# A change to a kernel

A Trainium2 kernel in raw Bass. Each change is traced through the code before it is run; then its result is given, and at the end why.

## The inputs

From the reference program:

~~~python
kernel_name = 'mk_decoder_postln_d1_seqx_r8_675d49'
~~~

The reference program's inputs, by name, type and shape:

~~~text
x: float32 [4, 256, 256]
itok_BxS_13_99985: int32 [4, 256]
ctx_2048: float32 [4, 256, 256]
L0_attn_q_proj: float32 [256, 256]
L0_attn_k_proj: float32 [256, 256]
L0_attn_v_proj: float32 [256, 256]
L0_attn_o_proj: float32 [256, 256]
L0_ffn_Wr: float32 [256, 4]
L0_ffn_br: float32 [4]
L0_ffn_Wg: float32 [4, 256, 1024]
L0_ffn_Wu: float32 [4, 256, 1024]
L0_ffn_Wd: float32 [4, 1024, 256]
~~~

## The kernel

This version passes the check below. Parts that the changes do not touch are left out, as marked.

~~~python
from contextlib import ExitStack
import numpy as np
import concourse.bass as bass
import concourse.mybir as mybir
F32, F16, BF16, I32 = mybir.dt.float32, mybir.dt.float16, mybir.dt.bfloat16, mybir.dt.int32
ALU, ACT, AX = mybir.AluOpType, mybir.ActivationFunctionType, mybir.AxisListType
P = 128
B, S, D = 4, 256, 256
H, DK = 16, 16
E, F = 4, 1024
T = B * S
NT = T // P
TB = S // P
NK = D // P
NF = F // P
NS = NT + E - 1
G = 4
NG = H // G
PAIRS = H // 2
# ... lines 20 to 25 stand in the diff
EPS = 1e-5
NEG = -3.0e38
PAD_TOKEN = 4096.0
NOWHERE = 8192.0
# ... lines 30 to 35 left out
CH = 1024
NCTX = E * NK * D // CH
EW = 2 * NK * F + NF * D
# ... lines 39 to 44 left out
def build(nc, x_tok, xT, ids, wqkvT, woT, ctxT, Wr, br, Wf, out):
    ctx = ExitStack()
    with ctx:
        def sb(name, shape, dt):
            return ctx.enter_context(nc.sbuf_tensor(name, shape, dt))
        def sem(name):
            return ctx.enter_context(nc.semaphore(name))
        wf_hi = sb("wf_hi", [P, E * EW], F16)
        wf_lo = sb("wf_lo", [P, E * EW], F16)
        ring = sb("ring", [P, RING * CH], F32)
        xT_hi = sb("xT_hi", [P, NK * T], F16)
        xT_lo = sb("xT_lo", [P, NK * T], F16)
        ctx_hi, ctx_lo = xT_hi, xT_lo
        X1 = sb("X1", [P, NT, ROW], F32)
        identF = sb("identF", [P, P], F32)
        identH = sb("identH", [P, P], F16)
        identB = sb("identB", [P, P], BF16)
        before = sb("before", [P, P], F16)
        ones = sb("ones", [P, P], F16)
        maskS = sb("maskS", [P, G, P], BF16)
        maskT = sb("maskT", [P, G, P], BF16)
# ... lines 66 to 101 left out
        mv = sb("mv", [P, 2, 2], F32)
# ... lines 103 to 107 left out
        def carve(shape, dt):
            n = int(np.prod(shape))
            size = n * (4 if dt in (F32, I32) else 2)
            a = arena[:, at[0] // 4:(at[0] + size) // 4]
            at[0] += size
            assert at[0] <= ARENA, at[0]
            if dt != F32:
                a = a.bitcast(dt)
            names = "abcd"[:len(shape)]
            return a.rearrange(f"p ({' '.join(names)}) -> p {' '.join(names)}", **dict(zip(names, shape)))
        wqkv_hi = carve([NK, 3 * D], F16)
        wqkv_lo = carve([NK, 3 * D], F16)
        wo_hi = carve([NK, D], F16)
        wo_lo = carve([NK, D], F16)
        QT = [carve([H, S], F16) for _ in range(2)]
        KT = [carve([PAIRS, S], F16) for _ in range(2)]
        tail = E * EW - (H + PAIRS) * S
        QT.append(wf_hi[:, tail:tail + H * S].rearrange("p (h t) -> p h t", h=H))
# ... lines 126 to 137 stand in the diff
        mT = carve([S], F16)
        at[0] = 0
        XS = carve([NS, ROW], F32)
        X2 = carve([NS, ROW], F32)
        a_hi = [carve([NK, P], F16) for _ in range(2)]
        a_lo = [carve([NK, P], F16) for _ in range(2)]
        sg = carve([F], F32)
        hh = carve([F], F32)
        h_hi = carve([NF, P], F16)
        h_lo = carve([NF, P], F16)
        x2T = carve([NK, P], F32)
        xrow = carve([D], F32)
        res = [carve([D], F32) for _ in range(2)]
        fin = [carve([D], F32) for _ in range(2)]
        late = [carve([CH], F32) for _ in range(LATE)]
        ps = ctx.enter_context(nc.psum_tensor("ps", [P, 8, 512], F32))
        def ps16(k, rows=slice(0, P)):
            return ps[rows, k, :].bitcast(F16)
        sorted2 = nc.dram_tensor("sorted2", [NS * P, ROW], F32, kind="Internal").ap()
        sorted3 = nc.dram_tensor("sorted3", [NR3, ROW], F32, kind="Internal").ap()
        in_ids, in_wo, in_xtok, in_r = (sem(n) for n in ("in_ids", "in_wo", "in_xtok", "in_r"))
        in_wqkv = [sem(f"in_wqkv{k}") for k in range(NK)]
        in_xT = [sem(f"in_xT{b}") for b in range(B)]
        in_ch = [sem(f"in_ch{r}") for r in range(RING)]
        in_late = [sem(f"in_late{r}") for r in range(LATE)]
        const_z, const_r, const_s, const_m, const_q2, fillrow = (sem(n) for n in (
            "const_z", "const_r", "const_s", "const_m", "const_q2", "fillrow"))
        filled = sem("filled")
        w_hi, w_lo, x_hi, x_lo, c_hi, c_lo = (sem(n) for n in ("w_hi", "w_lo", "x_hi", "x_lo", "c_hi", "c_lo"))
        proj_qk, proj_v, qkv_hi, qkv_lo = (sem(n) for n in ("proj_qk", "proj_v", "qkv_hi", "qkv_lo"))
# ... lines 168 to 175 stand in the diff
        oh_rdy, cnt_rdy, cnt_sb, pos_rdy, tile_rdy = (sem(n) for n in ("oh_rdy", "cnt_rdy", "cnt_sb", "pos_rdy", "tile_rdy"))
        scat2, scat3 = sem("scat2"), sem("scat3")
        scat_out = [sem(f"scat_out{i}") for i in range(2)]
        ld2 = [sem(f"ld2_{i}") for i in range(NS)]
        ld3 = [sem(f"ld3_{i}") for i in range(PEEL + 2)]
        a2T, a2hi, a2lo, z_rdy, sg2, h2, h2T, h2hi, h2lo, y2, r2, bn2, mv2, rs2, x2_rdy, x2T_rdy, x2T_sb, lg_rdy = (
# ... lines 182 to 188 stand in the diff
                             "r3", "bn3", "mv3", "ve3", "xrow_rdy", "rs3", "f3"))
        def bank_qk(tt):
            return (0, 2, 3, 5)[tt] if tt < 2 * TB else 0
# ... lines 192 to 197 stand in the diff
            return 2 * TB + step // 2 if step % 2 == 0 and 2 * TB + step // 2 < NT else None
        def projected_at(step):
            return 2 * TB + (step + 1) // 2 if step % 2 == 1 and 2 * TB + (step + 1) // 2 < NT else None
        def chunk_dst(c, hi):
            if c < NCTX:
                return (ctx_hi if hi else ctx_lo)[:, c * CH:(c + 1) * CH]
            c -= NCTX
            return (wf_hi if hi else wf_lo)[:, c * CH:(c + 1) * CH]
# ... lines 206 to 223 left out
        def _(sp):
            sp.dma_start(ids_sb[:, :], ids).then_inc(in_ids, 16)
            sp.dma_start(xT_st[:, :, 0:S], xT[:, :, 0:S]).then_inc(in_xT[0], 16)
            for k in range(NK):
                sp.dma_start(wqkv_st[:, k], wqkvT[:, k]).then_inc(in_wqkv[k], 16)
            for b in range(1, B):
                sp.dma_start(xT_st[:, :, b * S:(b + 1) * S], xT[:, :, b * S:(b + 1) * S]).then_inc(in_xT[b], 16)
# ... lines 231 to 235 left out
            for scratch, rows in ((sorted2, NS * P), (sorted3, NR3)):
                sp.dma_start(scratch.rearrange("(n p) d -> p n d", p=P),
                             fill[:, :].unsqueeze(1).to_broadcast([P, rows // P, ROW])).then_inc(filled, 16)
            def load(n):
                if n < RING:
                    if n * CH < NK * T:
                        sp.wait_ge(x_lo, B)
                    else:
                        sp.wait_ge(w_lo, NK + 1)
                elif n >= NCH - LATE:
                    sp.wait_ge(res1, NT)
# ... lines 247 to 249 left out
                src = (ctxT[:, c * CH:(c + 1) * CH] if c < NCTX else
                       Wf[:, (c - NCTX) * CH:(c - NCTX + 1) * CH])
                dst, arrived, _ = staged(n)
                sp.dma_start(dst, src).then_inc(arrived, 16)
            def max_rows(b):
                sp.wait_ge(mT_done, b + 1)
                for par in range(2):
                    row = par * SLOT + 3 * DK
                    sp.dma_start(QT[b % 3][row:row + 1, par::2, :],
                                 mT[par * PAIRS:(par + 1) * PAIRS, :]).then_inc(m_row, 16)
# ... lines 260 to 270 left out
            sp.wait_ge(scat2, 16 * NT)
# ... lines 272 to 283 left out
        def _(pool):
            g = nc.gpsimd
            links = [0]
            def link(ins):
                links[0] += 1
                ins.then_inc(link_g, 1)
                pool.wait_ge(link_g, links[0])
# ... lines 291 to 301 left out
            link(g.memset(before[:, :].bitcast(F32), 0.0))
# ... lines 303 to 306 left out
            for j in range(2):
                g.memset(Qs[j][:, :, 3, :], 0.0)
                g.memset(Ks[j][:, :, 3, :], 0.0)
            link(g.affine_select(out=identH[:, :], in_=identH[:, :], compare_op=ALU.not_equal, fill=1.0,
                                 base=0, pattern=[[-1, P]], channel_multiplier=1))
            for j in range(2):
# ... lines 313 to 319 stand in the diff
            g.affine_select(out=maskS[:, :, :], in_=maskS[:, :, :], compare_op=ALU.is_ge, fill=NEG,
                            base=0, pattern=[[0, G], [-1, P]], channel_multiplier=1).then_inc(const_m, 1)
            g.memset(identF[:, :], 0.0)
            link(g.memset(maskT[:, :, :].bitcast(F32), 0.0))
            g.affine_select(out=identF[:, :], in_=identF[:, :], compare_op=ALU.not_equal, fill=1.0,
                            base=0, pattern=[[-1, P]], channel_multiplier=1)
            g.affine_select(out=maskT[:, :, :], in_=maskT[:, :, :], compare_op=ALU.is_ge, fill=NEG,
                            base=0, pattern=[[0, G], [1, P]], channel_multiplier=-1).then_inc(const_m, 1)
            pool.wait_ge(const_m, 2)
            link(g.memset(QT[2][SLOT:P, 0::2, :].bitcast(F32), 0.0))
            g.memset(QT[2][0:SLOT, 1::2, :].bitcast(F32), 0.0).then_inc(const_q2, 1)
            link(g.memset(QT[1][SLOT:P, 0::2, :].bitcast(F32), 0.0))
            g.memset(QT[1][0:SLOT, 1::2, :].bitcast(F32), 0.0).then_inc(const_q2, 1)
            pool.wait_ge(const_q2, 2)
            link(g.memset(fill[:, :], 0.0))
# ... lines 335 to 337 left out
            link(g.iota(X1[:, :, D], pattern=[[P, NT]], base=0, channel_multiplier=1,
                        allow_small_or_imprecise_dtypes=True))
            def inv_std(var, n, out_sem):
                link(g.tensor_scalar(veps[:, 0:n], var, EPS, None, ALU.add))
                g.tensor_tensor(rstd[:, 0:n], veps[:, 0:n], minus_half[:, 0:n], ALU.pow).then_inc(out_sem, 1)
            def scatter2(b):
                for j in range(TB):
                    tt = TB * b + j
                    pool.wait_ge(x1_rdy, tt + 1)
# ... lines 347 to 370 stand in the diff
            pool.wait_ge(mv1, NT)
            inv_std(mv[:, :, 1], TB, rs1)
            scatter2(B - 1)
            for i in range(NS):
                pool.wait_ge(mv2, i + 1)
                link(g.tensor_scalar(veps[:, i % 2:i % 2 + 1], mv[:, i % 2, 1:2], EPS, None, ALU.add))
                g.tensor_tensor(rstd[:, i % 2:i % 2 + 1], veps[:, i % 2:i % 2 + 1], minus_half[:, 0:1],
                                ALU.pow).then_inc(rs2, 1)
            for part, (first, last) in enumerate(PARTS):
                pool.wait_ge(pos_rdy, part + 2)
# ... lines 381 to 385 left out
            def back(i, p):
                pool.wait_ge(mv3, i + 1)
                g.tensor_scalar(veps[:, p:p + 1], mv[:, p, 1:2], EPS, None, ALU.add).then_inc(ve3, 1)
# ... lines 389 to 399 left out
        def _(act):
            a = nc.scalar
            def split_hi(n):
                src, arrived, value = staged(n)
                act.wait_ge(arrived, value)
                if ORDER[n] < NCTX:
                    act.wait_ge(proj_v, NT)
                a.activation(chunk_dst(ORDER[n], True), src, ACT.Copy, scale=W_SCALE).then_inc(c_hi, 1)
            def x_split(b):
                act.wait_ge(in_xT[b], 16)
                a.activation(xTv_hi[:, :, b * S:(b + 1) * S], xT_st[:, :, b * S:(b + 1) * S],
                             ACT.Copy).then_inc(x_hi, 1)
            def proj_hi(tt):
# ... lines 413 to 419 left out
                qk = ps[:, bank_qk(tt), :].rearrange("p (s h c) -> p s h c", s=2, h=H)
                rep = [P, H, 2, DK]
                a.activation(Ks[j][:, :, 0:3:2, :], qk[:, 1].unsqueeze(2).to_broadcast(rep), ACT.Copy,
                             scale=1 / W_SCALE).then_inc(qkv_hi, 1)
# ... lines 424 to 430 stand in the diff
                b, j = divmod(tt, TB)
                act.wait_ge(qT_rdy, tt + 1)
                a.activation(QT[b % 3][SLOT:P, 1::2, j * P:(j + 1) * P],
                             ps16(bank_qT(tt), slice(SLOT, P)).rearrange("p (h t) -> p h t", h=PAIRS),
                             ACT.Copy).then_inc(q_odd, 1)
            x_split(0)
            for k in range(NK):
                act.wait_ge(in_wqkv[k], 16)
                a.activation(wqkv_hi[:, k], wqkv_st[:, k], ACT.Copy, scale=W_SCALE).then_inc(w_hi, 1)
            x_split(1)
            def exps(b, g):
                n = NG * b + g
# ... lines 443 to 459 stand in the diff
                    act.wait_ge(wo_rdy, TB * b)
                a.activation(OT_hi, ps[:, 7, :].rearrange("p (j k t) -> p j k t", j=TB, k=NK),
                             ACT.Copy).then_inc(oT_hi, 1)
# ... lines 463 to 471 left out
            x_split(3)
            act.wait_ge(in_wo, 16)
            a.activation(wo_hi, wo_st, ACT.Copy, scale=W_SCALE).then_inc(w_hi, 1)
# ... lines 475 to 482 stand in the diff
                if stacked_at(step) is not None:
                    q_odds(stacked_at(step))
                if step >= 1 and n < ATT_CHUNKS:
                    split_hi(n)
# ... lines 487 to 492 stand in the diff
                act.wait_ge(lg_sb, part + 1)
                a.activation(ex[:, first:last, :], lg[:, first:last, :], ACT.Exp).then_inc(ex_rdy, 1)
            while n < NCH - LAST:
                split_hi(n)
                n += 1
            for s in range(NS + 6):
# ... lines 499 to 501 left out
                if s < NS:
# ... lines 503 to 505 left out
                    a.activation(a_hi[s % 2], ps[:, 0, 0:D].rearrange("p (k t) -> p k t", k=NK),
                                 ACT.Copy).then_inc(a2hi, 1)
                i = s - 1
                if 0 <= i < NS:
# ... lines 510 to 512 left out
                    a.activation(sg[:, 0:D], ps[:, 2, 0:D], ACT.Silu, scale=1 / W_SCALE).then_inc(sg2, 1)
                i = s - 2
                if 0 <= i < NS:
# ... lines 516 to 518 left out
                    a.activation(h_hi[:, 0:NK], ps[:, 3, 0:D].rearrange("p (k t) -> p k t", k=NK),
                                 ACT.Copy).then_inc(h2hi, 1)
                i = s - 5
                if 0 <= i < NS:
# ... lines 523 to 525 left out
                    a.activation(x2T, ps[:, 5, 0:D].rearrange("p (k t) -> p k t", k=NK),
                                 ACT.Copy).then_inc(x2T_sb, 1)
                for part, (_, last) in enumerate(PARTS[:-1]):
# ... lines 529 to 531 left out
            def x_row(i):
                act.wait_ge(a3T, i)
                a.activation(xrow, XS[:, bass.ds(i, 1), 0:D].rearrange("p o d -> p (o d)"),
                             ACT.Copy).then_inc(xrow_rdy, 1)
            def x_hi3(i, p):
# ... lines 537 to 539 left out
                a.activation(a_hi[p], ps[:, 6, 0:D].rearrange("p (k t) -> p k t", k=NK), ACT.Copy).then_inc(a3hi, 1)
            def silu(i, half):
# ... lines 542 to 544 left out
                a.activation(sg[:, half * 512:(half + 1) * 512], ps[:, 2 * half, :], ACT.Silu,
                             scale=1 / W_SCALE).then_inc(sg3, 1)
            def h_hi3(i):
# ... lines 548 to 550 left out
                a.activation(h_hi, ps[:, 4:6, :].rearrange("p c (k t) -> p (c k) t", t=P),
                             ACT.Copy).then_inc(h3hi, 1)
# ... lines 553 to 570 left out
            for c in range(2):
                act.wait_ge(endT, c + 1)
                a.activation(h_hi[:, 4 * c:4 * c + 4], ps[:, 4 + c, :].rearrange("p (k t) -> p k t", t=P),
                             ACT.Copy).then_inc(end_hi, 1)
        @block.vector
        def _(dve):
            v = nc.vector
            links = [0]
            def link(ins):
                links[0] += 1
                ins.then_inc(link_v, 1)
                dve.wait_ge(link_v, links[0])
            def split_lo(n):
                dve.wait_ge(c_hi, n + 1)
                v.scalar_tensor_tensor(out=chunk_dst(ORDER[n], False), in0=staged(n)[0], scalar=W_SCALE,
                                       in1=chunk_dst(ORDER[n], True), op0=ALU.mult,
                                       op1=ALU.subtract).then_inc(c_lo, 1)
# ... lines 588 to 605 left out
            def slots():
# ... lines 607 to 614 left out
                v.tensor_copy(pos_i[:, 0:NT], pos[:, 0:NT]).then_inc(pos_rdy, 1)
            def logits(part):
# ... lines 617 to 625 left out
                v.tensor_tensor(lg[:, r, :], lg[:, r, :], top[:, r].unsqueeze(2).to_broadcast([P, n, E]),
                                ALU.subtract).then_inc(lg_sb, 1)
            def top_expert(part):
# ... lines 629 to 637 left out
                v.tensor_tensor(oh[:, r, :], ohf[:, r, :], valid[:, r].unsqueeze(2).to_broadcast([P, n, E]),
                                ALU.mult).then_inc(oh_rdy, 1)
            def top_weight(part):
# ... lines 641 to 645 left out
                v.tensor_scalar(X2[:, r, D + 1], top[:, r], 1 / W_SCALE, None, ALU.mult).then_inc(w_rdy, 1)
            def places(part):
# ... lines 648 to 650 left out
                dve.wait_ge(scat2, 16 * NT)
                v.tensor_copy(cnt[:, :, r], ps[:, PART_BANK[part], 256:256 + n * E].rearrange("p (i e) -> p e i", e=E))
                link(v.tensor_tensor(cum[:, r, :], ps[:, PART_BANK[part], 0:n * E].rearrange("p (i e) -> p i e", e=E),
                                     region[:, :].unsqueeze(1).to_broadcast([P, n, E]), ALU.add))
                running()
                link(v.tensor_tensor(cum[:, r, :], cum[:, r, :], cnt[:, :, r].rearrange("p e i -> p i e"),
                                     ALU.subtract))
                link(v.tensor_tensor(where[:, r, :], cum[:, r, :],
                                     run[:, :, r].rearrange("p e i -> p i e"), ALU.add))
                link(v.tensor_tensor(where[:, r, :], where[:, r, :], oh[:, r, :], ALU.mult))
                link(v.reduce_sum(pos[:, r], where[:, r, :], AX.X))
                v.tensor_tensor(pos_i[:, r], pos[:, r], off[:, r], ALU.add).then_inc(pos_rdy, 1)
            def tile_rows():
                link(v.tensor_scalar(jump[:, :], nt_e[:, :], float(-P), float(T), ALU.mult, ALU.add))
                link(v.tensor_tensor(tile_ge[:, :, :], tile_ge[:, :, :],
                                     jump[:, 0:E - 1].unsqueeze(1).to_broadcast([P, NS, E - 1]), ALU.mult))
                link(v.reduce_sum(tile_row[:, :], tile_ge[:, :, :], AX.X))
                v.tensor_tensor(row_i[:, :], tile_row[:, :], steps[:, :], ALU.add).then_inc(row_rdy, 1)
# ... lines 669 to 673 left out
            link(ins)
            v.tensor_tensor(oh[:, 0:NT, :].rearrange("p i e -> p e i"), ge[:, 0:E, :], ge[:, 1:E + 1, :],
                            ALU.subtract).then_inc(oh_rdy, 1)
            def x_low(b):
                dve.wait_ge(x_hi, b + 1)
                t = slice(b * S, (b + 1) * S)
                v.tensor_tensor(xTv_lo[:, :, t], xT_st[:, :, t], xTv_hi[:, :, t], ALU.subtract).then_inc(x_lo, 1)
            x_low(0)
            for k in range(NK):
                dve.wait_ge(w_hi, k + 1)
                v.scalar_tensor_tensor(out=wqkv_lo[:, k], in0=wqkv_st[:, k], scalar=W_SCALE, in1=wqkv_hi[:, k],
                                       op0=ALU.mult, op1=ALU.subtract).then_inc(w_lo, 1)
# ... lines 686 to 689 left out
            dve.wait_ge(cnt_sb, 1)
            running()
            slot_tiles(0, NT)
            slots()
# ... lines 694 to 705 stand in the diff
                b, j = divmod(tt, TB)
                dve.wait_ge(kT_rdy, tt + 1)
                v.tensor_copy(KT[b % 3][:, :, j * P:(j + 1) * P],
                              ps16(bank_kT(tt)).rearrange("p (h t) -> p h t", h=PAIRS)).then_inc(kT_done, 1)
# ... lines 710 to 713 left out
            def maxima(b, g):
                n = NG * b + g
                dst = Mn[b % 2][:, :, :, 2 * g:2 * g + 2].rearrange("p t r a -> p t a r")
                dve.wait_ge(s_rdy, 2 * n + 1)
                v.tensor_reduce(dst[:, 0], ps[:, 0, :].rearrange("p (a r k) -> p a r k", a=2, r=2),
                                AX.X, ALU.max, negate=True).then_inc(maxed, 1)
                dve.wait_ge(s_rdy, 2 * n + 2)
                v.tensor_reduce(dst[:, 1],
                                ps[:, 1:3, :].rearrange("p c (a r k) -> p (a r) c k", a=2, r=2),
                                AX.XY, ALU.max, negate=True).then_inc(maxed, 1)
            def max_T(b):
                dve.wait_ge(mT_rdy, b + 1)
# ... lines 726 to 748 stand in the diff
                    dve.wait_ge(wo_rdy, TB * b)
                v.tensor_tensor(OT_lo, ps[:, 7, :].rearrange("p (j k t) -> p j k t", j=TB, k=NK), OT_hi,
                                ALU.subtract).then_inc(oT_lo, 1)
            def residual(b):
                for j in range(TB):
# ... lines 754 to 756 left out
                    v.scalar_tensor_tensor(out=X1[:, tt, 0:D], in0=ps[:, 7, j * D:(j + 1) * D], scalar=1 / W_SCALE,
                                           in1=X1[:, tt, 0:D], op0=ALU.mult, op1=ALU.add).then_inc(res1, 1)
            def stats1(b):
# ... lines 760 to 763 left out
                for j in range(TB):
                    tt = TB * b + j
                    dve.wait_ge(bn1, tt + 1)
                    if b >= 1 and j == 0:
                        dve.wait_ge(rs1, b)
                    v.bn_aggr(mv[:, j, :], st[:, j, :]).then_inc(mv1, 1)
            def norm1(b):
                dve.wait_ge(rs1, b + 1)
                for j in range(TB):
                    tt = TB * b + j
                    dve.wait_ge(mv1, tt + 1)
                    v.tensor_scalar(X1[:, tt, 0:D], X1[:, tt, 0:D], mv[:, j, 0:1], rstd[:, j:j + 1],
                                    ALU.subtract, ALU.mult).then_inc(x1_rdy, 1)
# ... lines 777 to 792 left out
            dve.wait_ge(w_hi, NK + 1)
            v.scalar_tensor_tensor(out=wo_lo, in0=wo_st, scalar=W_SCALE, in1=wo_hi,
                                   op0=ALU.mult, op1=ALU.subtract).then_inc(w_lo, 1)
            proj_lo(2 * TB)
# ... lines 797 to 814 stand in the diff
                        if b < B - 1:
                            stats1(b - 1)
                    elif g == 0 and b >= 2:
                        norm1(b - 2)
                if stacked_at(step) is not None:
                    stacks(stacked_at(step))
                if 1 <= step < STEPS - 1 and n < ATT_CHUNKS:
                    split_lo(n)
# ... lines 823 to 829 stand in the diff
            split_lo(n)
            n += 1
            residual(B - 1)
            stats1(B - 1)
            norm1(B - 1)
# ... lines 835 to 838 left out
            for s in range(NS + 6):
                for part, (_, last) in enumerate(PARTS[:-1]):
# ... lines 841 to 846 left out
                if s < NS:
                    dve.wait_ge(a2hi, s + 1)
                    v.tensor_tensor(a_lo[s % 2], ps[:, 0, 0:D].rearrange("p (k t) -> p k t", k=NK),
                                    a_hi[s % 2], ALU.subtract).then_inc(a2lo, 1)
                j = s - 3
                if 0 <= j < NS:
# ... lines 853 to 855 left out
                    v.scalar_tensor_tensor(out=res[j % 2], in0=ps[:, (4, 7)[j % 2], 0:D], scalar=inv,
                                           in1=XS[:, j, 0:D], op0=ALU.mult, op1=ALU.add).then_inc(r2, 1)
                i = s - 1
                if 0 <= i < NS:
# ... lines 860 to 862 left out
                    v.scalar_tensor_tensor(out=hh[:, 0:D], in0=ps[:, 2, 0:D], scalar=inv, in1=sg[:, 0:D],
                                           op0=ALU.mult, op1=ALU.mult).then_inc(h2, 1)
# ... lines 865 to 868 left out
                if 0 <= i < NS:
                    dve.wait_ge(h2hi, i + 1)
                    v.tensor_tensor(h_lo[:, 0:NK], ps[:, 3, 0:D].rearrange("p (k t) -> p k t", k=NK),
                                    h_hi[:, 0:NK], ALU.subtract).then_inc(h2lo, 1)
                if 0 <= j < NS:
                    dve.wait_ge(bn2, j + 1)
                    v.bn_aggr(mv[:, j % 2, :], st[:, j % 2, :]).then_inc(mv2, 1)
                i = s - 4
                if 0 <= i < NS:
                    dve.wait_ge(rs2, i + 1)
                    v.tensor_scalar(X2[:, i, 0:D], res[i % 2], mv[:, i % 2, 0:1], rstd[:, i % 2:i % 2 + 1],
                                    ALU.subtract, ALU.mult).then_inc(x2_rdy, 1)
# ... lines 881 to 890 left out
            def x_lo3(i, p):
                dve.wait_ge(a3hi, i + 1)
                v.tensor_tensor(a_lo[p], ps[:, 6, 0:D].rearrange("p (k t) -> p k t", k=NK),
                                a_hi[p], ALU.subtract).then_inc(a3lo, 1)
            def gated(i, half):
# ... lines 896 to 898 left out
                v.scalar_tensor_tensor(out=hh[:, half * 512:(half + 1) * 512], in0=ps[:, 2 * half + 1, :], scalar=inv,
                                       in1=sg[:, half * 512:(half + 1) * 512],
                                       op0=ALU.mult, op1=ALU.mult).then_inc(h3, 1)
            def h_lo3(i):
                dve.wait_ge(h3hi, i + 1)
                v.tensor_tensor(h_lo, ps[:, 4:6, :].rearrange("p c (k t) -> p (c k) t", t=P), h_hi,
                                ALU.subtract).then_inc(h3lo, 1)
            def statistics(i, p, scattered):
# ... lines 907 to 910 left out
                v.scalar_tensor_tensor(out=res[p], in0=ps[:, 7, 0:D], scalar=row[:, D + 1:D + 2],
                                       in1=row[:, 0:D], op0=ALU.mult, op1=ALU.add).then_inc(r3, 1)
# ... lines 913 to 916 left out
                v.bn_aggr(mv[:, p, :], st[:, p, :]).then_inc(mv3, 1)
            def finish(i, p):
                dve.wait_ge(rs3, i + 1)
                dve.wait_ge(mv3, i + 1)
                v.tensor_scalar(fin[p], res[p], mv[:, p, 0:1], rstd[:, p:p + 1],
                                ALU.subtract, ALU.mult).then_inc(f3, 1)
# ... lines 923 to 940 left out
            for c in range(2):
                dve.wait_ge(end_hi, c + 1)
                v.tensor_tensor(h_lo[:, 4 * c:4 * c + 4], ps[:, 4 + c, :].rearrange("p (k t) -> p k t", t=P),
                                h_hi[:, 4 * c:4 * c + 4], ALU.subtract).then_inc(end_lo, 1)
# ... lines 945 to 948 left out
        def _(pe):
# ... lines 950 to 955 left out
            def three(dst, x_h, x_l, w_h, w_l, nk):
                for k in range(nk):
                    for m, (xs, ws) in enumerate(((x_h, w_h), (x_h, w_l), (x_l, w_h))):
                        last = t.matmul(dst, xs(k), ws(k), start=(k == 0 and m == 0), stop=(k == nk - 1 and m == 2))
                return last
            def keep_warm(n, moving, bank=6):
                for _ in range(n):
# ... lines 963 to 965 left out
            count(7, 0, NT)
            def qkv(tt):
# ... lines 968 to 974 left out
                elif tt == NT - 1:
                    pe.wait_ge(oT_lo, 1)
                elif tt > 2 * TB:
                    pe.wait_ge(q_even, tt)
                    pe.wait_ge(q_odd, tt)
                three(ps[:, bank_v(tt), 0:D], xh, xl, lambda k: wqkv_hi[:, k, 2 * D:3 * D],
# ... lines 981 to 987 stand in the diff
                last.then_inc(kT_rdy, 1)
                for a in range(PAIRS):
                    last = t.transpose(ps16(bank_qT(tt))[:, a * P:(a + 1) * P],
                                       Qs[j][:, 2 * a:2 * a + 2].rearrange("p h s c -> p (h s c)"), identH[:, :])
                last.then_inc(qT_rdy, 1)
            def scores(b, g):
                n = NG * b + g
                q, k = QT[b % 3], KT[b % 3]
# ... lines 996 to 1006 stand in the diff
                    pe.wait_ge(q_odd, TB * (b + 1))
                if n >= 1:
                    pe.wait_ge(maxed, 2 * n - 1)
                for bank, qt, kt in ((0, 0, 0), (1, 1, 0), (2, 1, 1)):
                    if bank == 1 and n >= 1:
                        pe.wait_ge(maxed, 2 * n)
                    diag = qt == kt
# ... lines 1014 to 1016 left out
                    for i in range(G):
                        h = G * g + i
                        last = t.matmul(ps[:, bank, i * P:(i + 1) * P], q[:, h, qt * P:(qt + 1) * P],
                                        k[:, h // 2, kt * P:(kt + 1) * P], start=not diag,
                                        stop=(not diag) or i == G - 1)
                    if bank != 1:
                        last.then_inc(s_rdy, 1)
            def max_rows(b):
                pe.wait_ge(maxed, 2 * NG * (b + 1))
                if b >= 1:
                    pe.wait_ge(o_norm, NG * b - 2)
                for qt in range(TB):
                    last = t.transpose(ps16(bank_mT(b), slice(0, 2 * PAIRS))[:, qt * P:(qt + 1) * P],
                                       Mn[b % 2][:, qt].rearrange("p r a -> p (r a)"), identH[:, :])
                last.then_inc(mT_rdy, 1)
            def scores_T(b, g):
                n = NG * b + g
                q, k = QT[b % 3], KT[b % 3]
                if g == 0:
# ... lines 1036 to 1044 stand in the diff
                                 start=True, stop=False)
                    for i in range(G):
                        h = G * g + i
                        last = t.matmul(ps[:, bank, i * P:(i + 1) * P], k[:, h // 2, kt * P:(kt + 1) * P],
                                        q[:, h, qt * P:(qt + 1) * P], start=not diag,
# ... lines 1050 to 1075 stand in the diff
                    pe.wait_ge(q_even, NT - 1)
                    pe.wait_ge(q_odd, NT - 1)
                else:
                    pe.wait_ge(res1, TB * b)
                for j in range(TB):
                    for k in range(NK):
                        last = t.transpose(ps[:, 7, j * D + k * P:j * D + (k + 1) * P],
                                           On[:, j, k * P:(k + 1) * P], identF[:, :])
                last.then_inc(oT_rdy, 1)
            def out_project(b):
                pe.wait_ge(oT_lo, b + 1)
                if b == 0:
                    pe.wait_ge(w_lo, NK + 1)
                    pe.wait_ge(q_even, NT)
                    pe.wait_ge(q_odd, NT)
# ... lines 1091 to 1111 left out
            max_rows(0)
            stack_T(3)
            for step in range(STEPS):
                b, g = divmod(step, NG)
                if step == 0:
                    pe.wait_ge(const_m, 2)
                    pe.wait_ge(const_q2, 2)
                    for e in (kT_done, q_even, q_odd):
# ... lines 1120 to 1129 stand in the diff
                    pe.wait_ge(maxed, 2 * NG + 1)
                    qkv(2 * TB)
# ... lines 1132 to 1139 stand in the diff
                    pe.wait_ge(maxed, 2 * (step + AHEAD) + 1)
                    stack_T(stacked_at(step))
                if projected_at(step) is not None:
# ... lines 1143 to 1149 stand in the diff
            experts = [pe.value_load(tile_i[0:1, 0, i:i + 1], min_val=0, max_val=E - 1) for i in range(NS)]
            pe.wait_ge(res1, NT)
            pe.wait_ge(x1_rdy, NT)
            keep_warm(2 * WARM_GAP, wf_hi[:, 0:512])
            for s in range(NS + 7):
                if s < NS:
# ... lines 1156 to 1158 left out
                    for k in range(NK):
                        last = t.transpose(ps[:, 0, k * P:(k + 1) * P], XS[:, s, k * P:(k + 1) * P], identF[:, :])
# ... lines 1161 to 1173 left out
                if 0 <= i < NS:
# ... lines 1175 to 1177 left out
                    for k in range(NK):
                        last = t.transpose(ps[:, 3, k * P:(k + 1) * P], hh[:, k * P:(k + 1) * P], identF[:, :])
# ... lines 1180 to 1228 left out
            def gate_up(p, half, expert):
                for n in range(2):
                    at_ = lambda k, n=n: expert * EW + (n * NK + k) * F + half * 512
# ... lines 1232 to 1264 left out
            pe.wait_ge(pos_rdy, len(PARTS) + 1)
# ... lines 1266 to 1329 left out
~~~

## The check

Each version is built for the chip and then run in the instruction-level simulator with its race detector on. The run must end, and the outputs must be finite and agree with the reference within bounds. A version can fail by a data race, a semaphore race, a deadlock, NaN or inf, wrong values, a read of memory that it has not written, or a refusal by the build. The simulator fills memory that was never written with NaN and refuses most reads of bytes that still belong to an earlier tile. The race detector takes semaphore waits and drains, with what follows from them, as order. Queue order serves between TensorE's matmuls and transposes, except in the row-tile case below; on another engine it does not order a compute instruction's write after an earlier compute instruction's read, whatever the distance. It also counts as data races, when nothing orders them, two engines on one PSUM bank and 32-partition quadrant, reads included; two matmuls from different row tiles of one tiling mode into one bank and quadrant; and two Pool instructions in which different Q7 cores both read or both write the same 16 partitions, the cores being counted from each operand's start partition. A wait on an engine's compute instruction covers its earlier compute instructions. Most reads of SBUF or PSUM bytes last written under another tensor's name are refused, padding included.

## Change 1, to the kernel above

~~~diff
--- before.py
+++ after.py
@@ -20,6 +20,9 @@
 STEPS = B * NG
 AHEAD = NG + 1
 SLOT = 64
+HEAD = 32
+VW = DK + 1
+VROW = H * VW + HEAD - VW + 1
 ROW = D + 2
 VOCAB_PART = 12500 // E
 W_SCALE = 256.0
@@ -126,12 +129,11 @@
         KT.append(wf_hi[:, tail + H * S:].rearrange("p (h t) -> p h t", h=PAIRS))
         Qs = [carve([H, 4, DK], F16) for _ in range(2)]
         Ks = [carve([H, 4, DK], F16) for _ in range(2)]
-        Vs = carve([NT, H, 2 * DK + 2], F16)
-        Pf = carve([3, G * P], F32)
-        Ph = [carve([3, G * P], F16) for _ in range(2)]
-        Pl = [carve([3, G * P], F16) for _ in range(2)]
+        Vs = carve([NT, VROW], F32)
+        Pf = [carve([3, G * P], F32) for _ in range(2)]
+        OS = carve([S], F32)
         On = carve([TB, D], F32)
-        Oa = carve([TB * G, DK], F32)
+        Or = carve([TB * G], F32)
         OT_hi = carve([TB, NK, P], F16)
         OT_lo = carve([TB, NK, P], F16)
         Mn = [carve([TB, 2, PAIRS], F16) for _ in range(2)]
@@ -168,8 +170,8 @@
         kT_rdy, qT_rdy, kT_done, q_even, q_odd = (sem(n) for n in ("kT_rdy", "qT_rdy", "kT_done", "q_even", "q_odd"))
         s_rdy, maxed, mT_rdy, mT_done, m_row = (sem(n) for n in (
             "s_rdy", "maxed", "mT_rdy", "mT_done", "m_row"))
-        st_rdy, exped, p_lo, av_rdy, o_read, o_norm = (sem(n) for n in (
-            "st_rdy", "exped", "p_lo", "av_rdy", "o_read", "o_norm"))
+        st_rdy, exped, av_rdy, o_sb, oS_rdy, o_norm = (sem(n) for n in (
+            "st_rdy", "exped", "av_rdy", "o_sb", "oS_rdy", "o_norm"))
         oT_rdy, oT_hi, oT_lo, wo_rdy, res1, bn1, mv1, rs1, x1_rdy = (sem(n) for n in (
             "oT_rdy", "oT_hi", "oT_lo", "wo_rdy", "res1", "bn1", "mv1", "rs1", "x1_rdy"))
         link_v, link_g = sem("link_v"), sem("link_g")
@@ -182,7 +184,6 @@
             sem(n) for n in ("a2T", "a2hi", "a2lo", "z_rdy", "sg2", "h2", "h2T", "h2hi", "h2lo", "y2", "r2", "bn2", "mv2",
                              "rs2", "x2_rdy", "x2T_rdy", "x2T_sb", "lg_rdy"))
         lg_sb, ex_rdy, w_rdy, row_rdy = (sem(n) for n in ("lg_sb", "ex_rdy", "w_rdy", "row_rdy"))
-        p_lo_last = sem("p_lo_last")
         endT, end_hi, end_lo = sem("endT"), sem("end_hi"), sem("end_lo")
         a3T, a3hi, a3lo, gu_a, gu_b, sg3, h3, h3T, h3hi, h3lo, y3, r3, bn3, mv3, ve3, xrow_rdy, rs3, f3 = (
             sem(n) for n in ("a3T", "a3hi", "a3lo", "gu_a", "gu_b", "sg3", "h3", "h3T", "h3hi", "h3lo", "y3",
@@ -192,6 +193,8 @@
         def bank_v(tt):
             return (1, 7, 4, 6)[tt] if tt < 2 * TB else 7
         bank_kT, bank_qT = bank_qk, bank_v
+        def v_heads(tt):
+            return Vs[:, tt, 0:H * VW].rearrange("p (h c) -> p h c", h=H)
         def bank_mT(b):
             return 7 if b == 0 else 6
         def stacked_at(step):
@@ -313,7 +316,8 @@
                 last = g.memset(Ks[j][:, :, 3, 0:1], 1.0)
             last.then_inc(const_s, 1)
             g.memset(identB[:, :].bitcast(F32), 0.0)
-            g.memset(Vs[:, :, :, 2 * DK:2 * DK + 2], 1.0)
+            g.memset(Vs[:, :, 0:H * VW].rearrange("p t (h c) -> p t h c", c=VW)[:, :, :, DK], 1.0)
+            g.memset(Vs[:, :, H * VW:VROW], 0.0)
             link(g.memset(maskS[:, :, :].bitcast(F32), 0.0))
             g.affine_select(out=identB[:, :], in_=identB[:, :], compare_op=ALU.not_equal, fill=1.0,
                             base=0, pattern=[[-1, P]], channel_multiplier=1)
@@ -347,24 +351,12 @@
                     g.indirect_dma_start(sorted2[:, :], bass.IndirectOffsetOnAxis(ap=pos_i[:, tt:tt + 1], axis=0),
                                          X1[:, tt, :], None, bounds_check=NS * P - 1,
                                          oob_is_err=False).then_inc(scat2, 16)
-            for n in range(STEPS):
-                b, gr = divmod(n, NG)
-                if gr == 0 and b >= 2:
-                    pool.wait_ge(mv1, TB * (b - 1))
-                    inv_std(mv[:, :, 1], TB, rs1)
-                pool.wait_ge(exped, 4 * n + 2)
-                if n >= 2:
-                    pool.wait_ge(av_rdy, n - 1)
-                g.tensor_tensor(Pl[n % 2][:, 0], Pf[:, 0], Ph[n % 2][:, 0], ALU.subtract).then_inc(p_lo, 1)
-                if n < STEPS - 1:
-                    pool.wait_ge(exped, 4 * n + 4)
-                    for c in range(1, 3):
-                        g.tensor_tensor(Pl[n % 2][:, c], Pf[:, c], Ph[n % 2][:, c], ALU.subtract).then_inc(p_lo, 1)
-                if n >= 3 * NG + 1 and n - 3 * NG - 1 < B - 2:
-                    if n == 3 * NG + 1:
-                        pool.wait_ge(filled, 32)
-                        pool.wait_ge(pos_rdy, 1)
-                    scatter2(n - 3 * NG - 1)
+            pool.wait_ge(filled, 32)
+            pool.wait_ge(pos_rdy, 1)
+            for b in range(B - 2):
+                pool.wait_ge(mv1, TB * (b + 1))
+                inv_std(mv[:, :, 1], TB, rs1)
+                scatter2(b)
             pool.wait_ge(mv1, NT - TB)
             inv_std(mv[:, :, 1], TB, rs1)
             scatter2(B - 2)
@@ -424,7 +416,7 @@
                 a.activation(Qs[j][:, :, 0:2, :], qk[:, 0].unsqueeze(2).to_broadcast(rep), ACT.Copy,
                              scale=1 / W_SCALE).then_inc(qkv_hi, 1)
                 act.wait_ge(proj_v, tt + 1)
-                a.activation(Vs[:, tt, :, 0:DK],
+                a.activation(v_heads(tt)[:, :, 0:DK],
                              ps[:, bank_v(tt), 0:D].rearrange("p (h c) -> p h c", h=H), ACT.Copy,
                              scale=1 / W_SCALE).then_inc(qkv_hi, 1)
             def q_odds(tt):
@@ -443,17 +435,14 @@
                 act.wait_ge(st_rdy, 2 * n + 1)
                 if n >= 2:
                     act.wait_ge(av_rdy, n - 1)
-                a.activation(Ph[n % 2][:, 0], ps[:, 3, :], ACT.Exp, scale=DK ** -0.5).then_inc(exped, 1)
-                if g == 1 and b >= 1:
-                    o_hi(b - 1)
+                a.activation(Pf[n % 2][:, 0], ps[:, 3, :], ACT.Exp, scale=DK ** -0.5).then_inc(exped, 1)
+                act.wait_ge(st_rdy, 2 * n + 2)
+                a.activation(Pf[n % 2][:, 1:3], ps[:, 4:6, :], ACT.Exp, scale=DK ** -0.5).then_inc(exped, 1)
+            def o_copy(n):
+                act.wait_ge(av_rdy, n + 1)
                 if n >= 1:
-                    act.wait_ge(p_lo, 3 * (n - 1) + 1)
-                a.activation(Pf[:, 0], ps[:, 3, :], ACT.Exp, scale=DK ** -0.5).then_inc(exped, 1)
-                act.wait_ge(st_rdy, 2 * n + 2)
-                a.activation(Ph[n % 2][:, 1:3], ps[:, 4:6, :], ACT.Exp, scale=DK ** -0.5).then_inc(exped, 1)
-                if n >= 1:
-                    act.wait_ge(p_lo, 3 * n)
-                a.activation(Pf[:, 1:3], ps[:, 4:6, :], ACT.Exp, scale=DK ** -0.5).then_inc(exped, 1)
+                    act.wait_ge(oS_rdy, n)
+                a.activation(OS, ps[:, 6, 0:S], ACT.Copy).then_inc(o_sb, 1)
             def o_hi(b):
                 act.wait_ge(oT_rdy, b + 1)
                 if b >= 1:
@@ -475,8 +464,12 @@
             n = 0
             for step in range(STEPS):
                 b, g = divmod(step, NG)
+                if step >= 2:
+                    o_copy(step - 2)
                 if step != 1:
                     exps(b, g)
+                if b >= 1 and g == 1:
+                    o_hi(b - 1)
                 if step == 0:
                     proj_hi(2 * TB)
                     exps(0, 1)
@@ -487,6 +480,8 @@
                     n += 1
                 if projected_at(step) is not None:
                     proj_hi(projected_at(step))
+            o_copy(STEPS - 2)
+            o_copy(STEPS - 1)
             o_hi(B - 1)
             def exps_router(part):
                 first, last = PARTS[part]
@@ -694,12 +689,10 @@
             def proj_lo(tt):
                 j = tt % 2
                 qk = ps[:, bank_qk(tt), :].rearrange("p (s h c) -> p s h c", s=2, h=H)
-                vv = ps[:, bank_v(tt), 0:D].rearrange("p (h c) -> p h c", h=H)
-                for n, (lo, src, hi) in enumerate((
+                for lo, src, hi in ((
                         (Ks[j][:, :, 1, :], qk[:, 1], Ks[j][:, :, 0, :]),
-                        (Qs[j][:, :, 2, :], qk[:, 0], Qs[j][:, :, 0, :]),
-                        (Vs[:, tt, :, DK:2 * DK], vv, Vs[:, tt, :, 0:DK]))):
-                    dve.wait_ge(qkv_hi, 3 * tt + (2, 2, 3)[n])
+                        (Qs[j][:, :, 2, :], qk[:, 0], Qs[j][:, :, 0, :]))):
+                    dve.wait_ge(qkv_hi, 3 * tt + 2)
                     v.scalar_tensor_tensor(out=lo, in0=src, scalar=1 / W_SCALE, in1=hi,
                                            op0=ALU.mult, op1=ALU.subtract).then_inc(qkv_lo, 1)
             def stacks(tt):
@@ -726,23 +719,17 @@
                 if b >= 1:
                     dve.wait_ge(m_row, 32 * b)
                 v.tensor_copy(mT[0:2 * PAIRS, :], ps16(bank_mT(b), slice(0, 2 * PAIRS))[:, 0:S]).then_inc(mT_done, 1)
-            def outputs(b, g):
-                n = NG * b + g
-                o = ps[:, 6, 0:TB * G * (2 * DK + 1)].rearrange("p (a c) -> p a c", c=2 * DK + 1)
-                dve.wait_ge(av_rdy, n + 1)
-                if n >= 1:
-                    dve.wait_ge(o_norm, n)
-                inv_sum = ps[:, 6, 272:272 + TB * G]
-                v.reciprocal(inv_sum, o[:, :, 2 * DK])
-                v.tensor_reduce(Oa, o[:, :, 0:2 * DK].rearrange("p a (s c) -> p a c s", s=2),
-                                AX.X, ALU.add).then_inc(o_read, 1)
-                dve.wait_ge(o_read, n + 1)
+            def outputs(n):
+                b, g = divmod(n, NG)
+                o = ps[:, 6, S:2 * S].rearrange("p (q a c) -> p q a c", q=TB, a=G)
+                dve.wait_ge(oS_rdy, n + 1)
+                inv_sum = Or.rearrange("p (q a) -> p q a", q=TB)
+                link(v.reciprocal(inv_sum, o[:, :, :, DK]))
                 if g == 0 and b >= 1:
                     dve.wait_ge(oT_rdy, b)
                 dst = On[:, :, g * G * DK:(g + 1) * G * DK].rearrange("p q (a c) -> p q a c", c=DK)
-                v.tensor_tensor(dst, Oa.rearrange("p (q a) c -> p q a c", q=TB),
-                                inv_sum.rearrange("p (q a) -> p q a", q=TB).unsqueeze(3)
-                                .to_broadcast([P, TB, G, DK]), ALU.mult).then_inc(o_norm, 1)
+                v.tensor_tensor(dst, o[:, :, :, 0:DK], inv_sum.unsqueeze(3).to_broadcast([P, TB, G, DK]),
+                                ALU.mult).then_inc(o_norm, 1)
             def o_lo(b):
                 dve.wait_ge(oT_hi, b + 1)
                 if b >= 1:
@@ -797,18 +784,14 @@
             n = 0
             for step in range(STEPS):
                 b, g = divmod(step, NG)
+                if step >= 2:
+                    outputs(step - 2)
+                if b >= 1 and g == 2:
+                    o_lo(b - 1)
                 if step + AHEAD < STEPS:
                     maxima(*divmod(step + AHEAD, NG))
-                if step >= 1:
-                    if b >= 1 and g == 1:
-                        o_lo(b - 1)
-                    outputs(*divmod(step - 1, NG))
-                if g == 2 and b + 1 < B:
+                if g == 3 and b + 1 < B:
                     max_T(b + 1)
-                if step == STEPS - 1:
-                    dve.wait_ge(exped, 4 * STEPS)
-                    v.tensor_tensor(Pl[step % 2][:, 1:3], Pf[:, 1:3], Ph[step % 2][:, 1:3],
-                                    ALU.subtract).then_inc(p_lo_last, 1)
                 if b >= 1:
                     if g == 3:
                         residual(b - 1)
@@ -823,7 +806,8 @@
                     n += 1
                 if projected_at(step) is not None:
                     proj_lo(projected_at(step))
-            outputs(B - 1, NG - 1)
+            outputs(STEPS - 2)
+            outputs(STEPS - 1)
             stats1(B - 2)
             norm1(B - 2)
             o_lo(B - 1)
@@ -981,7 +965,8 @@
                       lambda k: wqkv_lo[:, k, 2 * D:3 * D], NK).then_inc(proj_v, 1)
             def stack_T(tt):
                 j = tt % 2
-                pe.wait_ge(qkv_lo, 3 * tt + 3)
+                pe.wait_ge(qkv_lo, 2 * tt + 2)
+                pe.wait_ge(qkv_hi, 3 * tt + 3)
                 for a in range(PAIRS):
                     last = t.transpose(ps16(bank_kT(tt))[:, a * P:(a + 1) * P],
                                        Ks[j][:, 2 * a:2 * a + 2].rearrange("p h s c -> p (h s c)"), identH[:, :])
@@ -996,11 +981,11 @@
                 step = n - AHEAD
                 if step >= 0:
                     if step == 0:
-                        pe.wait_ge(qkv_lo, 3 * 2 * TB + 2)
+                        pe.wait_ge(qkv_lo, 2 * 2 * TB + 2)
                     elif stacked_at(step - 1) is not None:
                         pe.wait_ge(kT_done, stacked_at(step - 1) + 1)
                     elif projected_at(step - 1) is not None:
-                        pe.wait_ge(qkv_lo, 3 * projected_at(step - 1) + 2)
+                        pe.wait_ge(qkv_lo, 2 * projected_at(step - 1) + 2)
                 if g == 0:
                     pe.wait_ge(kT_done, TB * (b + 1))
                     pe.wait_ge(q_even, TB * (b + 1))
@@ -1036,9 +1021,9 @@
                     pe.wait_ge(m_row, 32 * (b + 1))
                 for bank, kt, qt in ((3, 0, 0), (4, 0, 1), (5, 1, 1)):
                     if n >= 1 and bank == 3:
-                        pe.wait_ge(exped, 4 * n - 2)
+                        pe.wait_ge(exped, 2 * n - 1)
                     elif n >= 1 and bank == 4:
-                        pe.wait_ge(exped, 4 * n)
+                        pe.wait_ge(exped, 2 * n)
                     diag = qt == kt
                     if diag:
                         t.matmul(ps[:, bank, :], identB[:, :], maskT[:, :, :].rearrange("p a k -> p (a k)"),
@@ -1050,26 +1035,25 @@
                                         stop=(not diag) or i == G - 1)
                     if bank != 4:
                         last.then_inc(st_rdy, 1)
-            def values(b, g):
-                n = NG * b + g
-                pe.wait_ge(p_lo, 3 * n + (3 if n < STEPS - 1 else 1))
+            def values(n):
+                b, g = divmod(n, NG)
+                pe.wait_ge(exped, 2 * n + 2)
                 if g == 2 and b + 1 < B:
                     pe.wait_ge(mT_done, b + 2)
-                if n == STEPS - 1:
-                    pe.wait_ge(p_lo_last, 1)
                 if n >= 1:
                     pe.wait_ge(o_norm, n)
-                w = 2 * DK + 1
-                for i in range(G):
-                    h = G * g + i
-                    for qt, parts in ((0, ((0, 0),)), (1, ((1, 0), (2, 1)))):
-                        dst = ps[:, 6, (qt * G + i) * w:(qt * G + i + 1) * w]
-                        todo = [(p, c, kt) for c, kt in parts for p in (Ph, Pl)]
-                        for m, (p, c, kt) in enumerate(todo):
-                            last = t.matmul(dst, p[n % 2][:, c, i * P:(i + 1) * P],
-                                            Vs[:, TB * b + kt, h, 0:w],
-                                            start=m == 0, stop=m == len(todo) - 1)
+                for kt in range(TB):
+                    for i in range(G):
+                        at_ = (G * g + i) * VW
+                        q = Pf[n % 2][:, 0:2, i * P:(i + 1) * P] if kt == 0 else Pf[n % 2][:, 2, i * P:(i + 1) * P]
+                        last = t.matmul(ps[i * HEAD:(i + 1) * HEAD, 6, kt * P:S], Vs[:, TB * b + kt, at_:at_ + HEAD], q,
+                                        start=kt == 0, stop=kt == TB - 1, tile_position=(0, i * HEAD))
                 last.then_inc(av_rdy, 1)
+            def out_S(n):
+                pe.wait_ge(o_sb, n + 1)
+                for qt in range(TB):
+                    last = t.transpose(ps[:, 6, S + qt * P:S + (qt + 1) * P], OS[:, qt * P:(qt + 1) * P], identF[:, :])
+                last.then_inc(oS_rdy, 1)
             def out_T(b):
                 pe.wait_ge(o_norm, NG * (b + 1))
                 if b == 0:
@@ -1120,10 +1104,8 @@
                         pe.wait_ge(e, 2 * TB)
                 if step != 1:
                     scores_T(b, g)
-                if g == 3 and b + 1 < B:
-                    max_rows(b + 1)
-                if b >= 1 and g == 1:
-                    out_T(b - 1)
+                if step >= 2:
+                    out_S(step - 2)
                 if step == 0:
                     scores(1, 0)
                     pe.wait_ge(x_lo, 3)
@@ -1132,8 +1114,12 @@
                     scores_T(0, 1)
                 if step + AHEAD < STEPS:
                     scores(*divmod(step + AHEAD, NG))
+                if b >= 1 and g == 1:
+                    out_T(b - 1)
+                if g == 3 and b + 1 < B:
+                    max_rows(b + 1)
                 if step >= 1:
-                    values(*divmod(step - 1, NG))
+                    values(step - 1)
                 if b >= 1 and g == 3:
                     out_project(b - 1)
                 if stacked_at(step) is not None:
@@ -1143,7 +1129,9 @@
                     pe.wait_ge(x_lo, projected_at(step) // TB + 1)
                     pe.wait_ge(maxed, 2 * (step + AHEAD) + 1)
                     qkv(projected_at(step))
-            values(B - 1, NG - 1)
+            out_S(STEPS - 2)
+            values(STEPS - 1)
+            out_S(STEPS - 1)
             out_T(B - 1)
             out_project(B - 1)
             pe.wait_ge(tile_rdy, 1)
~~~

### Trace

1. The hunks, in order.
- Constants: HEAD=32, VW=17, VROW = 16·17+32−17+1 = 288.
- Carves: Vs becomes fp32 [NT,288]; Pf is two fp32 buffers; OS and Or are new; Ph, Pl and Oa go.
- Semaphores: p_lo, o_read and p_lo_last go; o_sb and oS_rdy come.
- `v_heads` is a view of Vs.
- Pool: memsets of the ones column and the tail of Vs; the P-low loop goes; batches 0 and 1 of inv_std/scatter2 become a plain loop.
- ACT: Vs written through v_heads; two exps per step (exped 2 per step); `o_copy` reads bank 6 into OS; o_hi moves after exps.
- DVE: proj_lo loses its V part (qkv_lo 2 per tile); `outputs(n)` reads transposed bank 6; `o_lo` moves from g==1 to g==2; outputs lags by two steps; max_T moves to g==3.
- PE: waits renumbered; `values` uses column tiles into bank 6; `out_S` is new; out_T and max_rows move after scores.

2. Space. Vs goes from 8·16·34·2 = 8704 to 8·288·4 = 9216 bytes. Pf+Ph+Pl was 6144+6144+6144 = 18432 and is now 12288. OS adds 1024; Oa (512) becomes Or (32). The total shrinks, so the `ARENA` assert is met if it was before.

3. Vs contents. Does the 32-column slice read unwritten bytes? The largest slice starts at 15·17 = 255 and ends at 287, below 288. Columns h·17..h·17+15 come from proj_hi, column h·17+16 from the ones memset, and 272..287 from the zero memset. The extra rows hold the next heads' finite values. Pool's later `const_m` increments come after those memsets, and PE has `pe.wait_ge(const_m, 2)` at step 0. This closes.

4. values. With kt=0, the moving operand is Pf chunks 0 and 1, which are (kt0,qt0) and (kt0,qt1): 256 columns into `ps[i*32:.., 6, 0:256]`. With kt=1, chunk 2 is (kt1,qt1), into columns 128:256 with start False. Does a start of another head clear these bits? Head i writes quadrant i only, and the Trainium skill's PSUM page states that the zero region is the bank on the quadrants written. The column tile 32i agrees with the output's start partition. K is 128 for all, so there is one row tile. The accumulation is right.

5. out_S and outputs. OS is [128, 256]; each transpose puts [queries, 4·32] at S+qt·128, and the view (q a c) with q=2, a=4 gives c=32. Element 16 is the sum. The reciprocal is linked before its use. Layout closes.

6. Bank 6 reuse. values(n) waits `o_norm >= n`, which follows outputs(n−1), oS_rdy n, out_S(n−1) and o_sb n. So o_copy(n−1) has read before the rewrite. max_rows(b+1) at step 4b+3 needs o_norm 4(b+1)−2 = 4b+2, which outputs(4b+1) gives at the same DVE step, first in line. It closes.

7. Exps and scores. scores_T(n) waits exped 2n−1 for bank 3, met by the first exp of n−1, and 2n for bank 4, met by the second. Pf[n%2] is rewritten after av_rdy n−1, which is values(n−2). Correct.

8. Renumbering of qkv_lo. proj_lo makes two increments per tile; stack_T waits 2tt+2 and qkv_hi 3tt+3; scores waits 2·tt+2. These match.

9. The steps, first trips. At step 2, PE issues out_S(0), which needs o_sb 1 from o_copy(0) at ACT step 2, which needs av_rdy 1 from values(0) at PE step 1. DVE step 2 runs outputs(0) on oS_rdy 1. Then values(1) at the end of PE step 2 needs o_norm 1. No cycle.

10. Middle trip, step 5 (b=1, g=1). PE order: scores_T, out_S(3), scores(step+AHEAD = 10), out_T(0), values(4), then `projected_at(5)` = 4+6//2 = 7, which is below NT = 8, so qkv(7). out_T(0) needs o_norm 4, from outputs(3) at DVE step 5: met by out_S(3).

11. Inside qkv(7) stands `elif tt == NT - 1: pe.wait_ge(oT_lo, 1)`, directly ahead of the V projection into bank_v(7) = 7. The head of that if-chain is left out, but the following `elif tt > 2 * TB` would cover tile 7 as well, so the separate branch is there for tile 7. The wait guards bank 7 against the reads of o_hi(0)/o_lo(0).

12. Who raises oT_lo to 1? Only `o_lo(0)`, on DVE. It used to run at g==1, step 5. Now it is `if b >= 1 and g == 2: o_lo(b - 1)`, at step 6, and it follows `if step >= 2: outputs(step - 2)`. Does DVE get there?

13. DVE step 5. Outputs(3), maxima(10), and later proj_lo(7), which waits qkv_hi 3·7+2 = 23. At first sight that already blocks, but the first two activations of proj_hi(7) stand ahead of `act.wait_ge(proj_v, tt + 1)`. If PE issues the q/k product before the oT_lo wait (those lines are left out), 23 can be reached. So this wait alone does not decide.

14. DVE step 6. First `outputs(4)`: `dve.wait_ge(oS_rdy, 5)`. oS_rdy 5 is given by out_S(4), issued by PE at step 6 under `if step >= 2: out_S(step - 2)`. That stands behind qkv(7) of PE step 5 in PE's program. PE is held at oT_lo 1; oT_lo 1 comes from o_lo(0), which stands after outputs(4) in DVE's program.

15. The cycle is therefore: PE at qkv(7) waits for oT_lo; DVE at outputs(4) waits for oS_rdy 5; each engine's instruction that would release the other is further on in its own stream. A sequencer's wait holds back what follows it. ACT adds a second arm: proj_hi(7) at step 5 waits proj_v 8, which is behind the same PE wait, and o_copy(4), which out_S(4) needs, is at ACT step 6 behind it. Could another place issue out_S(4) or o_lo(0) earlier? The calls outside the loop are out_S(14), out_S(15) and o_lo(3). None does.

16. Remaining places. out_project(0) at step 7 would need oT_lo 1 and is never reached. Pool's scatter loop waits mv1 2, from stats1(0), also after step 6. Tail calls pair up: out_S(14), values(15), out_S(15) against o_copy(14), o_copy(15) and outputs(14), outputs(15).

17. Weighing. Layout, bank reuse, sizes and counts hold in steps 2 to 9. The stall of steps 12 to 15 depends on no timing: on every schedule PE stops inside qkv(7), while DVE stops in proj_lo(7) or in outputs(4), and both arms need o_lo(0) first. No fault was found that is met before step 5. The forecast is a deadlock around steps 5 and 6, with oT_lo at 0.

Verdict before the run: it deadlocks (chance of passing: 4 in 100).

### Result

The version deadlocked.

~~~text
DeadlockException: Deadlock detected!
simulate(): machine quiescent with 44 timeline(s) still parked — deadlock:
  core 0 I-1305: parked on SemWait { wait: SyncWait { sync_type: semaphore, id: 152, ant_name: Some("oS_rdy"), wait_mode: sem_ge_imm, wait_value: Some(5), wait_reg: None }, receive_overhead_ns: 7 }
  core 0 I-2648: parked on SemWait { wait: SyncWait { sync_type: semaphore, id: 156, ant_name: Some("oT_lo"), wait_mode: sem_ge_imm, wait_value: Some(1), wait_reg: None }, receive_overhead_ns: 29 }
~~~

## Trying a fix

Steps 12 to 15 found it. DVE waits in `outputs(4)` for `oS_rdy` 5, and PE in `qkv(7)` for `oT_lo` 1. The fault is `g == 2`, which puts `o_lo(0)` behind `outputs(4)`; it goes back to step 5.

~~~diff
--- before.py
+++ after.py
@@ -787,5 +787,5 @@
                 if step >= 2:
                     outputs(step - 2)
-                if b >= 1 and g == 2:
+                if b >= 1 and g == 1:
                     o_lo(b - 1)
                 if step + AHEAD < STEPS:
~~~

At step 5 `outputs(3)` gives `o_norm` 4, `out_T(0)` and `o_hi(0)` follow, and `o_lo(0)` raises `oT_lo` before `qkv(7)` needs it. PE's `scores` 10 stands ahead of `out_T(0)` but needs only the maxima of 9, so no new cycle forms there. At steps 9 and 13 `res1` and `wo_rdy` are already supplied. The counts and the space stay as they are. The risk is a race or a value fault that the stall hid in the new bank 6 path. Chance of passing: 85 in 100.

The patched version passed the check.

The run confirms that `o_lo` at `g == 1` cures the deadlock and that no race or value fault lay behind it; the patched version was not run on a chip. The rest of the change stays; given up is DVE's distance of a step between `out_T(b - 1)` and `o_lo(b - 1)`. By the printed code, directly after `maxima` would also serve; that place was not run. One correction: `scores` 10 also waits for `kT_done` 7, which `stacks(6)` gives at step 4.

## Why change 1 failed

The rule comes from the code: a call that raises a semaphore has to stand, in its own engine's stream, ahead of any wait that only later instructions of the engine held on that semaphore can satisfy. Before the change `o_lo(b - 1)` stood at `g == 1`, in the same step as `qkv(7)`. A chip would hang as well: the Trainium skill's page on hangs names an unsatisfiable set of semaphore waits as a cause.

The trace in hindsight. Steps 11 to 14 decided it, and they hold. Step 13 left open whether DVE stops in `proj_lo(7)`; the message shows a wait for `oS_rdy` 5, which settles that doubt. `o_copy(5)` waits for the same count, but it stands behind ACT's held `proj_hi(7)`, so the parked wait is the one in `outputs(4)`. The doubt rested on left-out lines, as did step 11 on the head of the if-chain.

The patched version frees both arms of step 15 with the one call.

To carry over. When a software-pipelined loop moves a producer call to a later step, list every wait on its semaphore, including those hidden in a branch for one tile such as `tt == NT - 1`, and check that the producer still stands in its engine's stream before anything that needs the waiter's later instructions.
